# A change to a kernel

A Trainium2 kernel in raw Bass. Each change is traced through the code before it is run; then its result is given, and at the end why.

## The inputs

From the reference program:

~~~python
kernel_name = 'mk_perceiver_d2_seqx_r8_276f8c'
~~~

The reference program's inputs, by name, type and shape:

~~~text
x: float32 [8, 64, 512]
ctx_4096: float32 [8, 1601, 512]
L0_xattn_Wq: float32 [512, 4096]
L0_xattn_bq: float32 [4096]
L0_xattn_Wkv: float32 [512, 2048]
L0_xattn_bkv: float32 [2048]
L0_xattn_Wo: float32 [4096, 512]
L0_xattn_bo: float32 [512]
L0_attn_W_in: float32 [2048, 512]
L0_attn_conv_w: float32 [1024, 4]
L0_attn_conv_b: float32 [1024]
L0_attn_W_x: float32 [64, 1024]
L0_attn_W_dt: float32 [1024, 32]
L0_attn_b_dt: float32 [1024]
L0_attn_A_log: float32 [1024, 16]
L0_attn_D: float32 [1024]
L0_attn_W_out: float32 [512, 1024]
L0_ffn_weight: float32 [512, 512]
L0_ffn_bias: float32 [512]
L1_attn_wq: float32 [512, 512]
L1_attn_wk: float32 [512, 512]
L1_attn_wv: float32 [512, 512]
L1_attn_wo: float32 [512, 512]
L1_ffn_w_gate: float32 [8, 170, 64]
L1_ffn_w_up: float32 [8, 170, 64]
L1_ffn_w_down: float32 [8, 64, 170]
~~~

## The kernel

This version passes the check below. Parts that the changes do not touch are left out, as marked.

~~~python
from contextlib import ExitStack
import numpy as np
import concourse.bass as bass
from concourse import mybir
from concourse.alu_op_type import AluOpType as ALU
F32 = mybir.dt.float32
F32R = mybir.dt.float32r
ACT = mybir.ActivationFunctionType
AX_X = mybir.AxisListType.X
AX_XY = mybir.AxisListType.XY
P = 128
class Scope:
# ... lines 13 to 22 left out
    def sb(self, name, shape, dt=F32):
        return self.stack.enter_context(self.nc.sbuf_tensor(f"{self.name}_{name}", shape, dt))
    def ps(self, name, shape):
        return self.stack.enter_context(self.nc.psum_tensor(f"{self.name}_{name}", shape, F32))
    def sem(self, name):
        self.sems.append(self.nc.alloc_semaphore(f"{self.name}_{name}"))
        return self.sems[-1]
# ... lines 30 to 33 left out
def product(nc, out, left, right, first, last):
    nc.tensor.matmul(out, left[0], right[0], start=first, stop=False)
    nc.tensor.matmul(out, left[0], right[1], start=False, stop=False)
    return nc.tensor.matmul(out, left[1], right[0], start=False, stop=last)
# ... lines 38 to 44 left out
        _, _, KC, self.S = ctx_t.shape
# ... lines 46 to 69 left out
class EarlyWeights:
    def __init__(self, nc, scope, wk, wv):
        self.nc, self.wk, self.wv = nc, wk, wv
        _, _, KC, D = wk.shape
# ... lines 74 to 95 left out
class OutputInputs:
    def __init__(self, scope, context, early, o_dram, wo):
        B, _, _, GL = o_dram.shape
        G, H = wo.shape[2:]
# ... lines 100 to 109 left out
def cross_attention(nc, context, early, following, wk, wv, bk, bv, ident, ones, q_dram, o_dram):
    B, _, KC, S = context.ctx_t.shape
    NKV = wk.shape[0]
    D = wk.shape[3]
    NQ = q_dram.shape[3]
    NU = NQ // P
    SE, TILES = context.SE, context.TILES
    NC = -(-S // P)
# ... lines 118 to 142 left out
    with Scope(nc, "xa") as sc:
# ... lines 144 to 149 left out
        v_hi, v_lo = sc.sb("v_hi", [P, NC, 2 * D], F32R), sc.sb("v_lo", [P, NC, 2 * D], F32R)
        st = sc.sb("st", [P, 2, NG, NQ, 2])
        pt_hi, pt_lo = sc.sb("pt_hi", [P, NC, NQ], F32R), sc.sb("pt_lo", [P, NC, NQ], F32R)
        mx, sums = sc.sb("mx", [P, 2, NQ]), sc.sb("sums", [P, 2, NQ])
        sum_hi, sum_lo = sc.sb("sum_hi", [P, NQ], F32R), sc.sb("sum_lo", [P, NQ], F32R)
        nmx = sc.sb("nmx", [P, NU])
        diag, ones_r = sc.sb("diag", [P, NQ], F32R), sc.sb("ones_r", [P, P], F32R)
        rden = sc.sb("rden", [P, NQ])
        o_sb = sc.sb("o_sb", [P, 2, NQ])
# ... lines 159 to 162 left out
        o_ps = sc.ps("o_ps", [P, 2, 512])
# ... lines 164 to 177 left out
        o_full, sum_full, rden_set, on_set, o_free = (
            sc.sem(n) for n in ("o_full", "sum_full", "rden_set", "on_set", "o_free"))
# ... lines 180 to 186 left out
        def by_chunk(t, p):
# ... lines 188 to 190 left out
            return t[0:rows(NC - 1), NC - 1:NC, :].unsqueeze(2)
        def d_ps(j, alone=False):
            if alone:
                return m_ps[:, 0, :]
            return o_ps[:, j % 2, NQ:2 * NQ]
# ... lines 196 to 200 left out
        def _(sp):
# ... lines 202 to 209 left out
            def store(b, j):
                sp.wait_ge(o_free, unit(b, j) + 1)
                apart(sp, passed_sp)
                sp.dma_start(o_dram[b, j], o_sb[:, j % 2]).then_inc(o_out[j % 2], 16)
# ... lines 214 to 242 left out
        def _(pool):
# ... lines 244 to 271 left out
            def low(b, j, start=0):
                for p in range(start, NP):
                    pool.wait_ge(hi_set, unit(b, j) * NP + p + 1)
                    nc.gpsimd.tensor_tensor(by_chunk(pt_lo, p), scored(j, p).rearrange("p g q c -> p g c q"),
                                            by_chunk(pt_hi, p).bitcast(F32), ALU.subtract).then_inc(lo_set, 1)
# ... lines 277 to 298 left out
        def _(pe):
            def key_tile(b, j, t):
# ... lines 301 to 308 left out
                for kc in range(KC):
                    end = product(nc, kv_ps[:, n % 2, 0:w],
# ... lines 311 to 313 left out
            def value_tile(b, j, g):
# ... lines 315 to 318 left out
                for c in range(2 * g, min(2 * g + 2, NC)):
                    for kc in range(KC):
                        s = slice(c * P, c * P + rows(c))
                        o = (c % 2) * 2 * D
                        end = product(nc, kv_ps[0:rows(c), n % 2, o:o + 2 * D],
# ... lines 324 to 326 left out
            def scores(b, j):
                pe.wait_ge(q_split, unit(b, j) + 1)
                seen = -1
                for g in range(NG):
                    pe.wait_ge(s_free, free_before(b, j, g))
                    for c in range(2 * g, min(2 * g + 2, NC)):
# ... lines 333 to 337 left out
                        s = slice(c * P, c * P + r)
                        o = (c % 2) * NQ
                        end = product(nc, s_ps[0:r, g % NSLOT, o:o + NQ], (k_hi[:, s], k_lo[:, s]),
                                      (q_hi[:, j % 2], q_lo[:, j % 2]), True, True)
                    end.then_inc(s_full, 1)
            def turn_maxima(b, j):
                pe.wait_ge(mx_set, unit(b, j) + 1)
                for u in range(NU):
# ... lines 346 to 354 left out
            def attend(b, j, between=None, alone=False):
                pe.wait_ge(on_set, unit(b, j) + 1)
                pe.wait_ge(kv_free, b * KV_TILES + value_at(j) + NG + 2)
                d = slice((j % 2) * D, (j % 2 + 1) * D)
                for p, (a, z) in enumerate(PIECES):
# ... lines 360 to 367 left out
                    for c in range(2 * a, min(2 * z, NC)):
                        r = rows(c)
                        end = product(nc, o_ps[:, j % 2, 0:NQ], (v_hi[0:r, c, d], v_lo[0:r, c, d]),
                                      (pt_hi[0:r, c], pt_lo[0:r, c]), c == 0, c == NC - 1)
                    if alone and p == 1:
                        denominators(b, j, True).then_inc(sum_full, 1)
                if alone:
                    end.then_inc(o_full, 1)
                else:
                    denominators(b, j).then_inc(o_full, 1)
# ... lines 378 to 403 left out
        def _(act):
            def key_tile(b, j, t):
# ... lines 406 to 408 left out
                nc.scalar.activation(k_hi[:, c:c + w], kv_ps[:, n % 2, 0:w], ACT.Identity,
                                     bias=bk_sb[:, j % NKV:j % NKV + 1]).then_inc(kv_hi, 1)
            def value_tile(b, j, g):
# ... lines 412 to 415 left out
                nc.scalar.activation(v_hi[0:r, 2 * g:2 * g + m, :],
# ... lines 417 to 426 left out
            def diagonal(b, j):
                act.wait_ge(nmx_set, unit(b, j) + 1)
                for u in range(NU):
                    end = nc.scalar.activation(diag[:, u * P:(u + 1) * P], ident[:, :], ACT.Copy, scale=nmx[:, u:u + 1])
                end.then_inc(diag_set, 1)
            def exponential(b, j, p):
                t = scored(j, p)
                act.wait_ge(sub_set, unit(b, j) * NP + p + 1)
                nc.scalar.activation(t, t, ACT.Exp, scale=SCALE).then_inc(exp_set, 1)
            def high(b, j, p):
                act.wait_ge(exp_set, unit(b, j) * NP + p + 1)
                act.wait_ge(o_full, unit(b, j) + 1)
                nc.scalar.activation(by_chunk(pt_hi, p), scored(j, p).rearrange("p g q c -> p g c q"),
                                     ACT.Copy).then_inc(hi_set, 1)
            def sum_high(b, j):
                n = unit(b, j)
                act.wait_ge(sum_set, n + 1)
                if n > 0:
                    act.wait_ge(o_full, n + 1)
                nc.scalar.activation(sum_hi[:, :], sums[:, 1, :], ACT.Copy).then_inc(sum_hi_set, 1)
            def with_bias(b, j):
                act.wait_ge(on_set, unit(b, j) + 3)
                nc.scalar.activation(o_sb[:, j % 2], o_sb[:, j % 2], ACT.Identity,
                                     bias=bv_sb[:, j:j + 1]).then_inc(o_free, 1)
# ... lines 451 to 509 left out
        def _(dve):
# ... lines 511 to 517 left out
            def value_tile(b, j, g):
# ... lines 519 to 522 left out
                nc.vector.tensor_tensor(v_lo[0:r, 2 * g:2 * g + m, :],
                                        kv_ps[0:r, n % 2, 0:m * 2 * D].rearrange("p (c d) -> p c d", c=m),
                                        v_hi[0:r, 2 * g:2 * g + m, :].bitcast(F32),
# ... lines 526 to 545 left out
            def negated(b, j):
                dve.wait_ge(mt_full, unit(b, j) + 1)
                nc.vector.tensor_reduce(nmx[:, :], m_ps[:, 0, :].rearrange("p (u k) -> p u k", u=NU), AX_X, ALU.max,
                                        negate=True).then_inc(nmx_set, 1)
            def shifted(b, j, p):
# ... lines 551 to 553 left out
                nc.vector.tensor_tensor(t, t, m_ps[0:r, 1, :].unsqueeze(1).unsqueeze(3).broadcast_to([r, g, q, m]),
# ... lines 555 to 572 left out
            def low(b, j, p):
                dve.wait_ge(hi_set, unit(b, j) * NP + p + 1)
                nc.vector.tensor_tensor(by_chunk(pt_lo, p), scored(j, p).rearrange("p g q c -> p g c q"),
                                        by_chunk(pt_hi, p).bitcast(F32), ALU.subtract).then_inc(lo_dve, 1)
            def normalise(b, j, alone=False):
# ... lines 578 to 580 left out
                else:
                    dve.wait_ge(o_full, n + 2)
                nc.vector.reciprocal(rden[:, :], d_ps(j, alone)).then_inc(rden_set, 1)
                dve.wait_ge(rden_set, n + 1)
                if alone:
                    dve.wait_ge(o_full, n + 2)
                dve.wait_ge(o_out[j % 2], (b * (NKV // 2) + j // 2 + 1) * 16)
                nc.vector.tensor_tensor(o_sb[:, j % 2], o_ps[:, j % 2, 0:NQ], rden[:, :], ALU.mult).then_inc(on_set, 1)
            def first():
# ... lines 590 to 592 left out
                dve.sem_inc(o_full, 1)
# ... lines 594 to 640 left out
    def __init__(self, eng, sem, start=0):
        self.eng, self.sem, self.count = eng, sem, start
# ... lines 643 to 646 left out
def layernorm_transposed(nc, name, x_sb, xt_hi, xt_lo, ident, load=None, prepare=None, eps=1e-5, batches=None):
    _, RT, H = x_sb.shape
    KC = H // P
    with Scope(nc, name) as sc:
# ... lines 651 to 678 left out
        def _(dve):
            step = Chain(dve, own)
            nc.vector.memset(eps_sb[:, :], eps).then_inc(eps_set, 1)
            def inverse(r):
                dve.wait_ge(std_set, r + 1)
                nc.vector.reciprocal(rstd[:, r:r + 1], std[:, r:r + 1]).then_inc(rstd_set, 1)
# ... lines 685 to 697 left out
        def _(act):
            act.wait_ge(eps_set, 1)
            nc.scalar.activation(first[:, :], eps_sb[:, :], ACT.Sqrt)
            for r in range(RT):
                act.wait_ge(var_set, r + 1)
                nc.scalar.activation(std[:, r:r + 1], mv[:, r, 1:2], ACT.Sqrt, bias=eps_sb[:, 0:1]).then_inc(std_set, 1)
# ... lines 704 to 713 left out
class RowNorm:
    def __init__(self, nc, scope, x_sb, xt_hi, xt_lo, ident, t_ps, eps=1e-5):
        self.nc, self.x_sb, self.xt_hi, self.xt_lo, self.ident, self.t_ps, self.eps = (
            nc, x_sb, xt_hi, xt_lo, ident, t_ps, eps)
        _, RT, H = x_sb.shape
        self.RT, self.KC = RT, H // P
# ... lines 720 to 737 left out
    def scaled(self, dve, r):
        dve.wait_ge(self.std_set, r + 1)
        self.nc.vector.reciprocal(self.rstd[:, r:r + 1], self.std[:, r:r + 1]).then_inc(self.rstd_set, 1)
# ... lines 741 to 750 left out
    def deviation(self, act, r):
        act.wait_ge(self.var_set, r + 1)
        self.nc.scalar.activation(self.std[:, r:r + 1], self.mv[:, r, 1:2], ACT.Sqrt,
                                  bias=self.eps_sb[:, 0:1]).then_inc(self.std_set, 1)
# ... lines 755 to 767 left out
def queries(nc, x_sb, ident, xt_hi, xt_lo, wq, bq, q_dram, context, early):
    NKV, _, KC, GD = wq.shape
    D = P
    G = GD // D
    B = q_dram.shape[0]
    R = xt_hi.shape[2]
    with Scope(nc, "q") as sc:
# ... lines 775 to 809 left out
        def evacuate(act, j0, i):
            act.wait_ge(q_out[i], (j0 + 2) * 8)
            for g in range(G):
                n = (j0 + i) * G + g
                act.wait_ge(q_full, n + 1 + 2 * G)
                nc.scalar.activation(q_sb[:, i, :, g, :], q_ps[:, g, :].rearrange("p (b l) -> p b l", b=B),
                                     ACT.Identity, bias=bq_sb[:, bass.ds(n, 1)]).then_inc(q_set, 1)
# ... lines 817 to 846 left out
        def _(pe):
            pe.sem_inc(q_full, 2 * G)
            pe.sem_inc(q_set, G)
            with pe.Fori(0, NKV // 2) as h:
                j0 = 2 * h
                for i in range(2):
                    pe.wait_ge(w_lo_set, j0 + i + 1)
                    for g in range(G):
                        pe.wait_ge(q_set, (j0 + i) * G + g + 1)
                        for k in range(KC):
                            end = product(nc, q_ps[:, g, :],
# ... lines 858 to 860 left out
def attention_output(nc, x_sb, early, o_dram, wo, bo):
    B, NKV, D, GL = o_dram.shape
    G, H = wo.shape[2:]
    L = GL // G
    RT = B * L // P
    with Scope(nc, "wo") as sc:
# ... lines 867 to 871 left out
        ps = sc.ps("ps", [P, RT, 512])
# ... lines 873 to 883 left out
        def _(sp):
            sp.dma_start(bo_sb[:, :], bo.rearrange("(a n) -> a n", a=1).broadcast_to([P, H])).then_inc(bias_in, 16)
# ... lines 886 to 925 left out
        def _(pe):
            pe.sem_inc(used, 2)
            def pair(j0, first, last):
                for i in range(2):
                    for g in range(G):
                        pe.wait_ge(lo_set, (j0 + i + 2) * G + g + 1)
                        for r in range(RT):
                            rs = slice(r * P, (r + 1) * P)
                            end_of_all = last and i == 1 and g == G - 1
                            end = product(nc, ps[:, r, :], (o_hi[:, i, g, rs], o_lo[:, i, g, rs]),
# ... lines 936 to 945 left out
def mamba_project(nc, x_sb, ident, xt_hi, xt_lo, w_in, conv_w, conv_b, w_x, u_sb, gate_sb, ssm_sb, B):
    DC, _, _, KC, _ = w_in.shape
# ... lines 948 to 950 left out
    RT = R // P
    L = R // B
    with Scope(nc, "mp") as sc:
# ... lines 954 to 990 left out
        def _(pe):
            def ssm(c):
# ... lines 993 to 995 left out
                for r in range(RT):
                    rs = slice(r * P, (r + 1) * P)
                    end = product(nc, ssm_ps[:, r, 0:N], (u_hi[:, c % 2, rs], u_lo[:, c % 2, rs]),
                                  (wx_hi[:, c, :], wx_lo[:, c, :]), c == 0, c == DC - 1)
                end.then_inc(ssm_full, 1)
            for c in range(DC):
                pe.wait_ge(w_lo_set, c + 1)
                for part in range(2):
                    if c >= 2:
                        pe.wait_ge((x_read, gate_read)[part], c - 1)
                    for k in range(KC):
                        end = product(nc, xg_ps[:, 2 * (c % 2) + part, :],
# ... lines 1008 to 1084 left out
def mamba_parameters(nc, ssm_sb, u_sb, w_dt, b_dt, a_log, d_skip, ident, b_all, b_diag, c_all, dt_sb, dtu, a_sb, dk, work,
                     bc_dram, b_in, c_in, eps=1e-6):
    _, RT, N = ssm_sb.shape
# ... lines 1088 to 1090 left out
    with Scope(nc, "mr") as sc:
# ... lines 1092 to 1105 left out
        d_full, d_abs, d_read, e_set, ln_set, dt_set, scan_in, a_exp, a_set = (
            sc.sem(n) for n in ("d_full", "d_abs", "d_read", "e_set", "ln_set", "dt_set", "scan_in", "a_exp", "a_set"))
# ... lines 1108 to 1110 left out
        def _(sp):
# ... lines 1112 to 1119 left out
            for h in range(NS // HN):
                for at, (t, sem) in enumerate(((b_all, b_in), (c_all, c_in))):
# ... lines 1122 to 1125 left out
                    src = bc_dram[n:n + HN].rearrange("(a n) r -> a n r", a=1).broadcast_to([P, HN, R])
# ... lines 1127 to 1146 left out
        def _(dve):
# ... lines 1148 to 1154 left out
            step(nc.vector.reciprocal(ms[:, :, :], ms[:, :, :]))
            for i, (a, n) in enumerate(segments):
                for to in ((0, RANK) if i == 0 else (RANK + a,)):
                    nc.vector.tensor_tensor(nrm[:, :, to:to + n], ssm_sb[:, :, a:a + n],
                                            ms[:, :, i:i + 1].broadcast_to([P, RT, n]), ALU.mult).then_inc(nrm_set, 1)
# ... lines 1160 to 1175 left out
        def _(pe):
# ... lines 1177 to 1182 left out
            for c in range(DC):
                if c >= 4:
                    pe.wait_ge(d_read, c - 3)
                cs = slice(c * P, (c + 1) * P)
                nc.tensor.matmul(d_ps[:, c % 4, :], wd_hi[:, cs], n_both[:, :], start=True, stop=False)
                nc.tensor.matmul(d_ps[:, c % 4, :], wd_lo[:, cs], n_both[0:RANK, :], start=False, stop=True).then_inc(d_full, 1)
        @block.scalar
        def _(act):
            act.wait_ge(ms_set, 3)
            nc.scalar.activation(ms[:, :, :], ms[:, :, :], ACT.Sqrt, bias=eps_sb[:, 0:1]).then_inc(std_set, 1)
# ... lines 1193 to 1195 left out
            for c in range(DC):
                act.wait_ge(d_full, c + 1)
                nc.scalar.activation(dt_sb[:, c, :], d_ps[:, c % 4, :], ACT.Abs, bias=bd[:, c:c + 1]).then_inc(d_abs, 1)
            for c in range(DC):
                act.wait_ge(d_abs, c + 1)
                nc.scalar.activation(dt_sb[:, c, :], dt_sb[:, c, :], ACT.Exp, scale=-1.0).then_inc(e_set, 1)
            for c in range(DC):
                act.wait_ge(e_set, c + 1)
                nc.scalar.activation(dt_sb[:, c, :], dt_sb[:, c, :], ACT.Ln, bias=1.0).then_inc(ln_set, 1)
            act.wait_ge(scan_in, 32)
            nc.scalar.activation(a_sb[:, :, :], a_sb[:, :, :], ACT.Exp).then_inc(a_exp, 1)
def mamba_scan(nc, u_sb, gate_sb, b_all, b_diag, c_all, b_in, c_in, dt_sb, dtu, a_sb, dk, d_bu, h_c, w_out, wo_raw, ident):
    DC, R = dt_sb.shape[1:]
    NS = c_all.shape[1]
    RT = b_diag.shape[2]
    DB, HN, B, L = d_bu.shape[1:]
    NH = NS // HN
    HC = h_c.shape[1]
# ... lines 1214 to 1228 left out
    with Scope(nc, "ms") as sc:
# ... lines 1230 to 1255 left out
        def _(act):
            def decay(i):
# ... lines 1258 to 1266 left out
                for n in range(HN):
                    end = nc.scalar.activation(out[:, n, :, 1:L],
                                               dt_sb[:, c, :].rearrange("p (b l) -> p b l", b=B)[:, :, 1:L],
                                               ACT.Exp, scale=a_sb[:, c, h * HN + n:h * HN + n + 1])
# ... lines 1271 to 1288 left out
        def _(pool):
# ... lines 1290 to 1296 left out
            def outputs(i):
# ... lines 1298 to 1301 left out
                nc.gpsimd.tensor_tensor(by_state(h_c, i % HC), by_state(h_c, i % HC),
                                        c_all[:, h * HN:(h + 1) * HN, :], ALU.mult).then_inc(hc_pool, 1)
            nc.gpsimd.memset(zero[:, :, :, :], 0.0).then_inc(zero_set, 1)
            for i in range(STEPS):
                c, h = divmod(i, NH)
                if not turned(i):
# ... lines 1308 to 1314 left out
                    nc.gpsimd.tensor_tensor(by_state(d_bu, i % DB), b_all[:, at:at + HN, :],
                                            dtu[:, c % 2, :].unsqueeze(1).broadcast_to([P, HN, R]),
# ... lines 1317 to 1327 left out
        def _(dve):
            def output(c):
                dve.wait_ge(y_full, NH * (c + 1))
                nc.vector.scalar_tensor_tensor(out=u_sb[:, c, :], in0=u_sb[:, c, :], scalar=dk[:, c:c + 1],
                                               in1=y_ps[:, c % 2, :], op0=ALU.mult, op1=ALU.add).then_inc(y_out, 1)
            for i in range(STEPS + 1):
                if i < STEPS:
# ... lines 1335 to 1342 left out
                    if pooled(i) and i >= HC:
                        dve.wait_ge(y_full, i - HC + 1)
                    nc.vector.tensor_tensor_scan(flat(h_c, i % HC) if pooled(i) else h_ps[i % DA][:, :],
                                                 decays, inputs, 0.0, ALU.mult, ALU.add).then_inc(h_set, 1)
                    if h == NH // 2 and c > 0:
                        output(c - 1)
                if i > 0 and not pooled(i - 1):
# ... lines 1350 to 1352 left out
                    if at >= HC:
                        dve.wait_ge(y_full, at - HC + 1)
                    if at < NH:
                        dve.wait_ge(c_in[h], 16)
                    nc.vector.tensor_tensor(by_state(h_c, at % HC), h_ps[at % DA][:, :].rearrange("p (n r) -> p n r", n=HN),
                                            c_all[:, h * HN:(h + 1) * HN, :], ALU.mult).then_inc(hc_dve, 1)
            output(DC - 1)
# ... lines 1360 to 1363 left out
        def _(pe):
# ... lines 1365 to 1381 left out
            def outputs(i):
# ... lines 1383 to 1389 left out
                for n in range(HN):
                    end = nc.tensor.matmul(y_ps[:, c % 2, :], ident[:, :], by_state(h_c, i % HC)[:, n, :],
# ... lines 1392 to 1403 left out
def mamba_output(nc, x_sb, y_sb, raw, following):
    DC, R = y_sb.shape[1:]
    H = raw.shape[2]
    RT = R // P
    with Scope(nc, "mo") as sc:
        w_hi, w_lo = sc.sb("w_hi", [P, DC, H], F32R), sc.sb("w_lo", [P, DC, H], F32R)
        y_hi, y_lo = sc.sb("y_hi", [P, DC, R], F32R), sc.sb("y_lo", [P, DC, R], F32R)
        ps = sc.ps("ps", [P, RT, 512])
# ... lines 1412 to 1434 left out
        def _(pe):
            for c in range(DC):
                pe.wait_ge(lo_set, c + 1)
                for r in range(RT):
                    rs = slice(r * P, (r + 1) * P)
                    end = product(nc, ps[:, r, :], (y_hi[:, c, rs], y_lo[:, c, rs]), (w_hi[:, c, :], w_lo[:, c, :]),
# ... lines 1441 to 1443 left out
def mamba(nc, x_sb, ident, B, w_in, conv_w, conv_b, w_x, w_dt, b_dt, a_log, d_skip, w_out,
          following):
    RT = x_sb.shape[1]
    H = x_sb.shape[2]
# ... lines 1448 to 1474 left out
class TernaryWeights:
    def __init__(self, nc, scope, w, bias):
        self.nc, self.w, self.bias = nc, w, bias
        KC, H = w.shape[1:]
# ... lines 1479 to 1503 left out
    def finish(self, dve, bank, step):
# ... lines 1505 to 1509 left out
        step(nc.vector.reciprocal(scale[:, :], tot[:, 0:1]))
        step(nc.vector.scalar_tensor_tensor(out=scale[:, :], in0=scale[:, :], scalar=tot[:, 1:2], in1=few[:, :],
                                            op0=ALU.mult, op1=ALU.add))
def ternary_linear(nc, x_sb, xt_hi, xt_lo, weights, ones):
    KC, H = weights.w.shape[1:]
    R = xt_hi.shape[2]
    RT = R // P
    with Scope(nc, "tl") as sc:
        tot_ps = sc.ps("tot_ps", [P, 512])
        ps = sc.ps("ps", [P, RT, 512])
        bias_sb = sc.sb("bias", [P, H])
# ... lines 1521 to 1523 left out
        def _(sp):
            bias = weights.bias.rearrange("(a n) -> a n", a=1).broadcast_to([P, H])
            sp.dma_start(bias_sb[:, :], bias).then_inc(bias_in, 16)
# ... lines 1527 to 1538 left out
        def _(pe):
            weights.totals(pe, tot_ps, ones)
            for r in range(RT):
                rs = slice(r * P, (r + 1) * P)
# ... lines 1543 to 1547 left out
def context_attention(nc, x_sb, xt, ctx, ident):
    B, S, H = ctx.shape
    KC, L = xt.shape[1], xt.shape[4]
    BR = P // L
    SE = S + S % 2
    NC = -(-S // P)
# ... lines 1554 to 1566 left out
    PARTS = [slice(0, 2), slice(2, 3), slice(3, KC)]
# ... lines 1568 to 1578 left out
    def place(b):
        r, at = divmod(b, BR)
        return slice(at * L, (at + 1) * L), r
    with Scope(nc, "ca") as sc:
# ... lines 1583 to 1594 left out
        layernorm_transposed(nc, "ca_ln", x_sb, xt[:, :, :, 0], xt[:, :, :, 1], ident, load_first, batches=BR)
# ... lines 1596 to 1599 left out
        rden = sc.sb("rden", [P, BR])
# ... lines 1601 to 1609 left out
        pv_done, rden_set, x_part, c_free, lo_last, part_set = (
            sc.sem(n) for n in ("pv_done", "rden_set", "x_part", "c_free", "lo_last", "part_set"))
# ... lines 1612 to 1652 left out
        def _(pe):
# ... lines 1654 to 1663 left out
            def score_part(b, t, part):
# ... lines 1665 to 1669 left out
                for k in range(KC)[PARTS[part]]:
                    def both():
                        return nc.tensor.matmul(s_ps[:, t % 2, 0:w], xt[:, k, b].rearrange("p i l -> p (i l)"),
                                                t_hi[:, k, c:c + w], start=k == 0, stop=k == KC - 1)
                    if k == 0:
                        both()
                    nc.tensor.matmul(s_ps[0:L, t % 2, 0:w], xt[:, k, b, 0], t_lo[:, k, c:c + w],
                                     start=False, stop=False)
                    if k > 0:
                        end = both()
                if part == len(PARTS) - 1:
                    end.then_inc(s_full, 1)
            def pv(b, c):
# ... lines 1683 to 1693 left out
                def both():
                    return nc.tensor.matmul(c_ps[:, :], pt[0:r, c].rearrange("p i l -> p (i l)"), n_hi[0:r, c, :],
                                            start=c == 0, stop=c == NC - 1)
                if c == 0:
                    both()
                end = nc.tensor.matmul(c_ps[0:L, :], pt[0:r, c, 0, :], n_lo[0:r, c, :], start=False, stop=False)
                if c > 0:
                    end = both()
# ... lines 1702 to 1746 left out
        def _(act):
# ... lines 1748 to 1754 left out
            def step(b, has1, has2):
# ... lines 1756 to 1767 left out
                if has1:
                    act.wait_ge(nmax_set, b + 2)
                    nc.scalar.activation(prob[:, 0:S], prob[:, 0:S], ACT.Exp, bias=nmax[:, 0:1],
                                         accum_out=den[:, :]).then_inc(exp_set, 1)
# ... lines 1772 to 1785 left out
        def _(dve):
# ... lines 1787 to 1808 left out
            def inverse(b):
                p, _ = place(b)
                dve.wait_ge(exp_set, b + 1)
                nc.vector.reciprocal(rden[p, b % BR:b % BR + 1], den[:, :]).then_inc(rden_set, 1)
            def residual(b):
                p, r = place(b)
                dve.wait_ge(pv_done, b * NG + NG)
                dve.wait_ge(rden_set, b + 1)
                for part in range(2):
                    if part:
                        dve.wait_ge(x_part, b + 1)
                    end = nc.vector.scalar_tensor_tensor(
                        out=x_sb[p, r, :], in0=c_ps[part * L:(part + 1) * L, :], scalar=rden[p, b % BR:b % BR + 1],
# ... lines 1822 to 1861 left out
class OctonionWeights:
# ... lines 1863 to 1867 left out
        KC = given["sign_in"].shape[1]
        self.O, self.D8, self.KC, self.MAIN = O, D8, KC, given["w_down"].shape[0]
# ... lines 1870 to 1912 left out
    def magnitude(self, act, spare, i):
# ... lines 1914 to 1920 left out
        self.nc.scalar.activation(spare[:, 0:w.shape[1]], w, ACT.Abs,
                                  accum_out=self.part[:, i:i + 1]).then_inc(self.part_set, 1)
# ... lines 1923 to 1942 left out
    def permuted(self, eng, out, src, sign, mask):
        n = out.shape[2]
        if mask == 0:
            return eng.tensor_tensor(out, src, sign.unsqueeze(2).broadcast_to([out.shape[0], 8, n]), ALU.mult)
# ... lines 1947 to 1949 left out
        for v in range(8):
# ... lines 1951 to 1953 left out
            to = (slice(None), *(x if b else slice(None) for x, b in zip(v, bits)))
            frm = (slice(None), *(1 - x if b else slice(None) for x, b in zip(v, bits)))
            sg = g[to]
            end = eng.tensor_tensor(o[to], s[frm], sg.unsqueeze(len(sg.shape)).broadcast_to([*sg.shape, n]), ALU.mult)
# ... lines 1958 to 1979 left out
def self_attention(nc, x_sb, xt_hi, xt_lo, w_qkv, w_o, rotary, head_mask, causal, ident, ones, B, NH, weights):
    RT, H = x_sb.shape[1:]
    KC = H // P
    R = RT * P
    L = R // B
    BR = P // L
    HD = H // NH
    HC = P // HD
    HP = P // L
    SCALE = float(HD) ** -0.5
    with Scope(nc, "sa") as top:
        qz_hi, qz_lo = (t[:, 0:RT * KC * BR * P].rearrange("p (r k b c) -> p r k b c", r=RT, k=KC, b=BR)
                        for t in weights.tern)
        kt_hi, kt_lo = (top.sb(n, [P, RT, KC, P], F32R) for n in ("kt_hi", "kt_lo"))
        v_hi, v_lo = (top.sb(n, [P, B, H], F32R) for n in ("v_hi", "v_lo"))
        hm, cm = top.sb("hm", [P, HC]), top.sb("cm", [P, L])
        with Scope(nc, "sa1") as sc:
# ... lines 1997 to 2014 left out
            xd = sc.sb("xd", [P, 2, 2, KC, HP, L], F32R)
# ... lines 2016 to 2021 left out
            units = [(i, r) for r in range(RT) for i in range(2)]
            def of_part(t, h):
                return t[h * L:(h + 1) * L].rearrange("p (m h d) -> p m h d", h=HP, d=HD)[:, :, h]
# ... lines 2025 to 2029 left out
            def _(pool):
                nc.gpsimd.memset(qz_hi[:, :, :, :, :].bitcast(F32), 0.0).then_inc(zero_set, 1)
                nc.gpsimd.memset(qz_lo[:, :, :, :, :].bitcast(F32), 0.0).then_inc(zero_set, 1)
                nc.gpsimd.memset(v_hi[:, :, :].bitcast(F32), 0.0).then_inc(zero_set, 1)
                nc.gpsimd.memset(v_lo[:, :, :].bitcast(F32), 0.0).then_inc(zero_set, 1)
                for b in range(B):
                    if b >= 2:
                        pool.wait_ge(v_full, b - 1)
                    for i, t in enumerate((xt_hi, xt_lo)):
                        nc.gpsimd.tensor_scalar(xd[:, b % 2, i], t[:, :, b * L:(b + 1) * L].bitcast(F32).unsqueeze(2)
                                                .broadcast_to([P, KC, HP, L]), 1.0, 1.0,
                                                ALU.mult, ALU.mult).then_inc(xd_set, 1)
            @block.tensor
            def _(pe):
# ... lines 2044 to 2051 left out
                for n, (i, r) in enumerate(units):
# ... lines 2053 to 2055 left out
                    for k in range(KC):
                        rs = slice(r * P, (r + 1) * P)
                        end = product(nc, p_ps[:, n % 2, :], (xt_hi[:, k, rs], xt_lo[:, k, rs]),
# ... lines 2059 to 2062 left out
                transposes(len(units) - 1)
                pe.wait_ge(w_lo_set, 3)
                for b in range(B):
# ... lines 2066 to 2068 left out
                    for k in range(KC):
                        rows = [xd[:, b % 2, i, k].rearrange("p h l -> p (h l)") for i in range(2)]
                        end = product(nc, v_ps[:, b % 2, :], rows,
                                      (w_hi[:, 2, k, :], w_lo[:, 2, k, :]), k == 0, k == KC - 1)
                    end.then_inc(v_full, 1)
            def turned(n, bank):
                i, r = units[n]
                if i:
                    return [(kt_hi[:, r], kt_lo[:, r], bank.rearrange("p (k c) -> p k c", k=KC))]
                v = bank.rearrange("p (k b l) -> p b k l", k=KC, b=BR)
                return [(qz_hi[:, r, :, b, b * L:(b + 1) * L], qz_lo[:, r, :, b, b * L:(b + 1) * L], v[:, b])
                        for b in range(BR)]
            @block.scalar
            def _(act):
# ... lines 2083 to 2092 left out
                for n in range(len(units)):
# ... lines 2094 to 2100 left out
                high(len(units) - 1)
                act.wait_ge(zero_set, 4)
                for b in range(B):
                    act.wait_ge(v_full, b + 1)
                    for h in range(HP):
                        end = nc.scalar.activation(of_part(v_hi[:, b, :], h), of_part(v_ps[:, b % 2, :], h), ACT.Copy)
                    end.then_inc(v_hi_set, 1)
            @block.vector
            def _(dve):
# ... lines 2110 to 2119 left out
                for n in range(len(units)):
# ... lines 2121 to 2128 left out
                    nc.vector.scalar_tensor_tensor(out=out[:, 1], in0=src[:, 0], scalar=rot[:, 1:2], in1=a[:, 1],
                                                   op0=ALU.mult, op1=ALU.add).then_inc(r_set, 1)
                    if n > 0:
                        low_part(n - 1)
                low_part(len(units) - 1)
                for b in range(B):
                    dve.wait_ge(v_hi_set, b + 1)
                    for h in range(HP):
                        end = nc.vector.tensor_tensor(of_part(v_lo[:, b, :], h), of_part(v_ps[:, b % 2, :], h),
                                                      of_part(v_hi[:, b, :], h).bitcast(F32), ALU.subtract)
                    end.then_inc(v_free, 1)
        o_sb = top.sb("o_sb", [P, RT, H])
        weights.place(top)
        wo_hi, wo_lo = top.sb("wo_hi", [P, KC, H], F32R), top.sb("wo_lo", [P, KC, H], F32R)
        with Scope(nc, "sa2") as sc:
# ... lines 2144 to 2158 stand in the diff
            block = sc.block()
            units = [(r, c) for r in range(RT) for c in range(KC)]
            NU = len(units)
            HA = HC // 2
            def of_batches(kt, n):
                r, c = units[n]
                return kt[:, r, c, :].rearrange("p (b l) -> p b l", b=BR).bitcast(F32)
            def blocks(eng, out, kt, n, a):
                for b in range(BR):
                    end = eng.tensor_tensor(out[:, n % 2, b, a:a + HA], of_batches(kt, n)[:, b].unsqueeze(1)
                                            .broadcast_to([P, HA, L]),
                                            hm[:, a:a + HA].unsqueeze(2).broadcast_to([P, HA, L]), ALU.mult)
                return end
            @block.sync
            def _(sp):
                sp.dma_start(wo_raw[:, :, :], w_o).then_inc(wo_in, 16)
                weights.load(sp)
            @block.gpsimd
            def _(pool):
                for n in range(NU):
                    if n >= 2:
# ... lines 2180 to 2185 stand in the diff
                        k = n - 4
                        pool.wait_ge(wo_hi_set, k + 1)
                        nc.gpsimd.tensor_tensor(wo_lo[:, k, :], wo_raw[:, k, :], wo_hi[:, k, :].bitcast(F32),
                                                ALU.subtract).then_inc(wo_lo_set, 1)
            @block.tensor
            def _(pe):
                def scores(n):
                    r, c = units[n]
                    pe.wait_ge(kb_act, n + 1)
                    pe.wait_ge(kb_pool, n + 1)
                    pe.wait_ge(kb_dve, n + 1)
                    if n >= 2:
                        pe.wait_ge(s_read, n - 1)
                    for b in range(BR):
                        end = product(nc, s_ps[:, n % 2, :], (qz_hi[:, r, c, b, :], qz_lo[:, r, c, b, :]),
                                      (kb_hi[:, n % 2, b].rearrange("p h l -> p (h l)"),
                                       kb_lo[:, n % 2, b].rearrange("p h l -> p (h l)")), b == 0, b == BR - 1)
                    end.then_inc(s_full, 1)
                def attend(n):
                    r, c = units[n]
                    pe.wait_ge(e_set, n + 1)
                    if n >= 2:
                        pe.wait_ge(t_lo_set, n - 1)
                    for i in range(HC // HP):
                        end = nc.tensor.transpose(t_ps[:, n % 2, i * P:(i + 1) * P],
                                                  s_sb[:, n % NS, i * HP:(i + 1) * HP, :].rearrange("p h l -> p (h l)"),
                                                  ident[:, :])
                    end.then_inc(t_full, 1)
# ... lines 2214 to 2227 stand in the diff
                    if n + 1 < NU:
                        scores(n + 1)
                    if 1 <= n <= NU:
                        attend(n - 1)
                    if n >= 2:
                        values(n - 2)
                    if n == NU:
                        pe.wait_ge(s_read, NU - 1)
                        weights.totals(pe, s_ps[:, NU % 2, :], ones)
            def high(act, n):
                act.wait_ge(t_full, n + 1)
                if n >= 2:
                    act.wait_ge(o_full, n - 1)
                nc.scalar.activation(pt_hi[:, n % 2].rearrange("p i c -> p (i c)"), t_ps[:, n % 2, :],
                                     ACT.Copy).then_inc(t_hi_set, 1)
            @block.scalar
            def _(act):
                def masked(n):
                    if n >= 2:
                        act.wait_ge(s_full, n - 1)
                    for h in range(HA):
                        end = nc.scalar.activation(kb_hi[:, n % 2, :, h, :], of_batches(kt_hi, n), ACT.Copy,
                                                   scale=hm[:, h:h + 1])
                    end.then_inc(kb_act, 1)
                masked(0)
                for n in range(NU):
# ... lines 2254 to 2265 stand in the diff
                    if 3 <= n < 3 + KC:
                        act.wait_ge(wo_in, 16)
                        nc.scalar.activation(wo_hi[:, n - 3, :], wo_raw[:, n - 3, :], ACT.Copy).then_inc(wo_hi_set, 1)
                    if NU - 6 <= n < NU - 2:
                        act.wait_ge(wo_lo_set, KC)
                        weights.magnitude(act, wo_raw[:, :, :].rearrange("p k h -> p (k h)"), n - NU + 6)
                high(act, NU - 1)
            @block.vector
            def _(dve):
                def softmax(n):
                    s = s_sb[:, n % NS]
                    dve.wait_ge(s_full, n + 1)
                    if n >= NS:
                        dve.wait_ge(t_full, n - NS + 1)
                    ins = nc.vector.scalar_tensor_tensor(
                        out=s, in0=s_ps[:, n % 2, :].rearrange("p (h l) -> p h l", h=HC), scalar=SCALE,
                        in1=cm[:, :].unsqueeze(1).broadcast_to([P, HC, L]), op0=ALU.mult, op1=ALU.add)
# ... lines 2283 to 2306 stand in the diff
                    if n + 1 < NU:
                        if n >= 1:
                            dve.wait_ge(s_full, n)
# ... lines 2310 to 2322 stand in the diff
            t_ps = sc.ps("t_ps", [P, RT, 512])
            ps = sc.ps("ps", [P, RT, 512])
            spare = sc.sb("spare", [P, weights.WIDEST])
            t_full, hi_set, lo_set, done = (sc.sem(n) for n in ("t_full", "hi_set", "lo_set", "done"))
            norm = RowNorm(nc, sc, x_sb, xt_hi, xt_lo, ident, t_ps)
            block = sc.block()
            @block.gpsimd
            def _(pool):
                pool.wait_ge(weights.sign_in_set, 48)
                pool.wait_ge(weights.up_tern, 1)
                weights.spread(nc.gpsimd, 1)
                weights.spread_left(nc.gpsimd, 1)
            @block.tensor
            def _(pe):
                def project(r):
                    pe.wait_ge(lo_set, r + 1)
                    rs = slice(r * P, (r + 1) * P)
                    for k in range(KC):
                        end = product(nc, ps[:, r, :], (ot_hi[:, k, rs], ot_lo[:, k, rs]),
                                      (wo_hi[:, k, :], wo_lo[:, k, :]), k == 0, k == KC - 1)
                    end.then_inc(done, 1)
                for r in range(RT):
                    for k in range(KC):
                        ks = slice(k * P, (k + 1) * P)
                        end = nc.tensor.transpose(t_ps[:, r, ks], o_sb[:, r, ks], ident[:, :])
# ... lines 2348 to 2375 left out
            def _(dve):
                step = Chain(dve, weights.own_up)
                def low(r):
                    dve.wait_ge(hi_set, r + 1)
                    rs = slice(r * P, (r + 1) * P)
# ... lines 2381 to 2408 left out
def octonion_ffn(nc, x_sb, xt_hi, xt_lo, weights):
    RT, H = x_sb.shape[1:]
    KC, FC, width, scale = weights.KC, weights.FC, weights.width, weights.scale
    R = RT * P
    with Scope(nc, "fo") as sc:
# ... lines 2414 to 2418 left out
        ps = sc.ps("ps", [P, RT, 512])
# ... lines 2420 to 2426 left out
        def _(pe):
            def down(c):
# ... lines 2429 to 2431 left out
                for r in range(RT):
                    rs = slice(r * P, (r + 1) * P)
# ... lines 2434 to 2510 left out
def attention_constants(L, HD):
    step = np.arange(P) % L
    angle = step.astype(np.float32)
    return {
        "rotary": np.stack([np.cos(angle), np.sin(angle), -np.sin(angle)], 1),
        "head_mask": (np.arange(P)[:, None] // HD == np.arange(P // HD)).astype(np.float32),
# ... lines 2517 to 2528 left out
def perceiver(nc, x, ctx, ctx_t, identity, xa, ma, fl, sa, of, out):
    B = ctx.shape[0]
    _, RT, H = x.shape
# ... lines 2532 to 2536 left out
    with Scope(nc, "all") as sc:
# ... lines 2538 to 2561 left out
        with Scope(nc, "fl") as s:
            ternary = TernaryWeights(nc, s, fl["w"], fl["bias"])
# ... lines 2564 to 2579 left out
def kernel(**inputs):
# ... lines 2581 to 2589 left out
    B, L, H = i["x"].shape
    S = i["ctx_4096"].shape[1]
    NKV, D, NH = 8, 128, 32
# ... lines 2593 to 2610 left out
    groups = {
# ... lines 2612 to 2632 left out
        "fl": {"w": rows(i["L0_ffn_weight"].T), "bias": lay(i["L0_ffn_bias"])},
# ... lines 2634 to 2638 left out
        "of": {
# ... lines 2640 to 2644 left out
            "sign_down": lay(np.broadcast_to(sign, (P, 8, 8))),
# ... lines 2646 to 2665 left out
~~~

## The check

Each version is built for the chip and then run in the instruction-level simulator with its race detector on. The run must end, and the outputs must be finite and agree with the reference within bounds. A version can fail by a data race, a semaphore race, a deadlock, NaN or inf, wrong values, a read of memory that it has not written, or a refusal by the build. The simulator fills memory that was never written with NaN and refuses most reads of bytes that still belong to an earlier tile.

## Change 1, to the kernel above

~~~diff
--- before.py
+++ after.py
@@ -2144,15 +2144,17 @@
             kb_hi, kb_lo = (sc.sb(n, [P, 2, BR, HC, L], F32R) for n in ("kb_hi", "kb_lo"))
             NS = 3
             s_sb = sc.sb("s_sb", [P, NS, HC, L])
-            nmx, sm = sc.sb("nmx", [P, 2, HC]), sc.sb("sm", [P, 2, HC])
-            rden = sc.sb("rden", [P, 2, KC, HC])
+            nmx, rden = sc.sb("nmx", [P, 2, HC]), sc.sb("rden", [P, HC])
+            head_sum = sc.sb("head_sum", [P, HP], F32R)
+            NO = 4
             pt_hi, pt_lo = (sc.sb(n, [P, 2, HC // HP, P], F32R) for n in ("pt_hi", "pt_lo"))
             s_ps = sc.ps("s_ps", [P, 2, 512])
             t_ps = sc.ps("t_ps", [P, 2, 512])
-            o_ps = sc.ps("o_ps", [P, 2, KC, BR, P])
+            o_ps = sc.ps("o_ps", [P, NO, 512])
             kb_act, kb_pool, kb_dve, s_full, s_read, d_set, e_set, rden_set, t_full, t_hi_set, t_lo_set = (
                 sc.sem(n) for n in ("kb_act", "kb_pool", "kb_dve", "s_full", "s_read", "d_set", "e_set", "rden_set",
                                     "t_full", "t_hi_set", "t_lo_set"))
+            sum_zero, sum_ones = sc.sem("sum_zero"), sc.sem("sum_ones")
             o_full, o_free = sc.sem("o_full"), sc.sem("o_free")
             wo_in, wo_hi_set, wo_lo_set = sc.sem("wo_in"), sc.sem("wo_hi_set"), sc.sem("wo_lo_set")
             wo_raw = sc.sb("wo_raw", [P, KC, H])
@@ -2180,6 +2182,12 @@
                         pool.wait_ge(s_full, n - 1)
                     blocks(nc.gpsimd, kb_hi, kt_hi, n, HA)
                     blocks(nc.gpsimd, kb_lo, kt_lo, n, 0).then_inc(kb_pool, 1)
+                    if n == 0:
+                        nc.gpsimd.memset(head_sum[:, :].bitcast(F32), 0.0).then_inc(sum_zero, 1)
+                        pool.wait_ge(sum_zero, 1)
+                        for h in range(HP):
+                            nc.gpsimd.memset(head_sum[h * L:(h + 1) * L, h:h + 1].bitcast(F32), 1.0).then_inc(sum_ones, 1)
+                        pool.wait_ge(sum_ones, HP)
                     if n == 1:
                         weights.zero(nc.gpsimd)
                     if 4 <= n < 4 + KC:
@@ -2214,14 +2222,20 @@
                 def values(n):
                     r, c = units[n]
                     pe.wait_ge(t_lo_set, n + 1)
-                    if c == 0 and r > 1:
-                        pe.wait_ge(o_free, r - 1)
+                    if n == 0:
+                        pe.wait_ge(sum_ones, HP)
+                    if n >= NO:
+                        pe.wait_ge(o_free, n - NO + 1)
+                    both = slice(r * BR, (r + 1) * BR)
+                    out = o_ps[:, n % NO, 0:BR * P].rearrange("p (b d) -> p b d", b=BR)
                     for i in range(HC // HP):
                         os = slice(i * HP * HD, (i + 1) * HP * HD)
                         cs = slice(c * P + i * HP * HD, c * P + (i + 1) * HP * HD)
-                        both = slice(r * BR, (r + 1) * BR)
-                        end = product(nc, o_ps[:, r % 2, c, :, os], (pt_hi[:, n % 2, i, :], pt_lo[:, n % 2, i, :]),
-                                      (v_hi[:, both, cs], v_lo[:, both, cs]), True, True)
+                        product(nc, out[:, :, os], (pt_hi[:, n % 2, i, :], pt_lo[:, n % 2, i, :]),
+                                (v_hi[:, both, cs], v_lo[:, both, cs]), True, True)
+                        total = o_ps[:, n % NO, BR * P + i * HP:BR * P + (i + 1) * HP]
+                        nc.tensor.matmul(total, pt_hi[:, n % 2, i, :], head_sum[:, :], start=True, stop=False)
+                        end = nc.tensor.matmul(total, pt_lo[:, n % 2, i, :], head_sum[:, :], start=False, stop=True)
                     end.then_inc(o_full, 1)
                 scores(0)
                 for n in range(NU + 2):
@@ -2254,12 +2268,9 @@
                     if n + 1 < NU:
                         masked(n + 1)
                     act.wait_ge(d_set, n + 1)
-                    if n >= 2:
-                        act.wait_ge(rden_set, n - 1)
                     for h in range(HC):
                         s = s_sb[:, n % NS, h, :]
-                        end = nc.scalar.activation(s, s, ACT.Exp, bias=nmx[:, n % 2, h:h + 1],
-                                                   accum_out=sm[:, n % 2, h:h + 1])
+                        end = nc.scalar.activation(s, s, ACT.Exp, bias=nmx[:, n % 2, h:h + 1])
                     end.then_inc(e_set, 1)
                     if n > 0:
                         high(act, n - 1)
@@ -2283,24 +2294,22 @@
                     ins.then_inc(s_read, 1)
                     dve.wait_ge(s_read, n + 1)
                     nc.vector.tensor_reduce(nmx[:, n % 2, :], s, AX_X, ALU.max, negate=True).then_inc(d_set, 1)
-                def divisors(n):
-                    r, c = units[n]
-                    dve.wait_ge(e_set, n + 1)
-                    nc.vector.reciprocal(rden[:, r % 2, c, :], sm[:, n % 2, :]).then_inc(rden_set, 1)
                 def low(n):
                     dve.wait_ge(t_hi_set, n + 1)
                     nc.vector.tensor_tensor(pt_lo[:, n % 2].rearrange("p i c -> p (i c)"), t_ps[:, n % 2, :],
                                             pt_hi[:, n % 2].rearrange("p i c -> p (i c)").bitcast(F32),
                                             ALU.subtract).then_inc(t_lo_set, 1)
-                def output(r):
-                    dve.wait_ge(o_full, (r + 1) * KC)
-                    dve.wait_ge(rden_set, (r + 1) * KC)
+                def output(n):
+                    r, c = units[n]
+                    dve.wait_ge(o_full, n + 1)
+                    nc.vector.reciprocal(rden[:, :], o_ps[:, n % NO, BR * P:BR * P + HC]).then_inc(rden_set, 1)
+                    dve.wait_ge(rden_set, n + 1)
                     for b in range(BR):
                         ls = slice(b * L, (b + 1) * L)
                         end = nc.vector.tensor_tensor(
-                            o_sb[ls, r, :].rearrange("p (c h d) -> p c h d", c=KC, d=HD),
-                            o_ps[ls, r % 2, :, b, :].rearrange("p c (h d) -> p c h d", d=HD),
-                            rden[ls, r % 2].unsqueeze(3).broadcast_to([L, KC, HC, HD]), ALU.mult)
+                            o_sb[ls, r, c * P:(c + 1) * P].rearrange("p (h d) -> p h d", d=HD),
+                            o_ps[ls, n % NO, b * P:(b + 1) * P].rearrange("p (h d) -> p h d", d=HD),
+                            rden[ls, :].unsqueeze(2).broadcast_to([L, HC, HD]), ALU.mult)
                     end.then_inc(o_free, 1)
                 blocks(nc.vector, kb_lo, kt_lo, 0, HA).then_inc(kb_dve, 1)
                 for n in range(NU + 2):
@@ -2310,13 +2319,11 @@
                         blocks(nc.vector, kb_lo, kt_lo, n + 1, HA).then_inc(kb_dve, 1)
                     if n < NU:
                         softmax(n)
-                    if n > KC and n % KC == 2 % KC:
-                        output(n // KC - 1)
-                    if 1 <= n <= NU:
-                        divisors(n - 1)
-                    if n >= 2:
+                    if 2 <= n:
                         low(n - 2)
-                output(RT - 1)
+                    if n >= 3:
+                        output(n - 3)
+                output(NU - 1)
                 weights.scales(dve, s_ps[:, NU % 2, :])
         with Scope(nc, "sa3") as sc:
             ot_hi, ot_lo = sc.sb("ot_hi", [P, KC, R], F32R), sc.sb("ot_lo", [P, KC, R], F32R)
~~~

### Trace

1. The diff, in its order.
 - Allocation: `sm` goes; `rden` becomes `[P, HC]`; `head_sum` `[P, HP]` F32R is new; `NO = 4`; `o_ps` becomes `[P, NO, 512]`; semaphores `sum_zero` and `sum_ones` are new.
 - Pool: three kinds of step at n == 0 (a zero memset, HP memsets of 1.0, two waits).
 - PE `values`: output bank `n % NO`, two extra matmuls per i into columns from `BR * P`, new `o_free` wait, `sum_ones` wait.
 - ACT: the exp loses `accum_out` and the `rden_set` wait.
 - DVE: `divisors` and its `e_set` wait go; `output` runs per unit with a reciprocal from PSUM.
 - DVE loop: `low(n - 2)`, then `output(n - 3)`, and `output(NU - 1)` at the end.

2. Sizes. The `ps` tiles of `[P, RT, 512]` hold H columns, so H = 512, KC = 4, HD = 16 and HC = 8. `t_ps` slots hold HC // HP * P = 512 columns, so HP = 2, L = 64, BR = 2. NU = 4 * RT. The old `o_ps` was 2*4*2*128*4 = 8192 bytes, four banks; the new one is 4*2048 = 8192 bytes. With `s_ps` and `t_ps` at two banks each, the eight banks are used as before. SBUF shrinks: `sm` 64 bytes and 224 of `rden` go, 8 come.

3. `head_sum`: who writes it before the first read? Pool memsets all of it to 0, waits `sum_zero` >= 1, then writes `head_sum[0:64, 0:1]` and `head_sum[64:128, 1:2]` with 1.0, each adding 1 to `sum_ones`. PE waits `sum_ones` >= 2 before `values(0)`. Both increments are needed for that value, so no other increment can meet it. Start partitions 0 and 64 in SBUF suit Pool. The F32 bitcast on an F32R tile is the form `v_hi` gets in `sa1`, and its untouched zeros are fed to matmuls. 1.0 needs no rounding.

4. Do the sums mean the same as the old `accum_out`? `pt_hi[:, slot, i, :]` has partitions (h, l) for heads 2i and 2i+1, and columns of queries. The product with `head_sum` gives, per query, the sum over l for each of the two heads. It lands at 256 + 2i and 256 + 2i + 1, i = 0..3, hence 256..263, in head order. `output` reads `BR * P:BR * P + HC`, the same eight columns. High plus low part gives the exp value again nearly to fp32. Units match the multiply: head h of unit c scales d columns h*16..h*16+15.

5. PSUM groups within one bank. For i = 0 the product writes `out[:, :, 0:32]` in three matmuls, the first with `start=True`; then `total` opens with `start=True` and closes. The Trainium skill's PSUM page says such a start clears the bits of the whole bank on the written quadrants but not the data. Does any open group lose its bits? The order is product complete, total complete, next i; no group is open when another starts. The bytes of i = 0 stay for the reader. Columns 0..255 and 256..263 fit in 512; the moving operand has N = 2, even, and `total` starts at a multiple of 8 bytes. Shapes agree: stationary `[128, 128]`, moving `[128, 2]`, output `[128, 2]`.

6. Slot reuse in `o_ps`. `values(4)` waits `o_free` >= 1, which `output(0)` gives on its last multiply. The reciprocal of `output(0)` came earlier and was waited on by `rden_set` >= 1. `values(5)` waits for 2, and `values(NU-1)` for NU - 4. Readers of bank n % 4 are thus through before PE writes it. While DVE reads bank n, PE may write n+1 to n+3 only, which are other banks.

7. `pt_hi` and `pt_lo` reuse. `high(n)` waits `o_full` >= n - 1, that is `values(n - 2)`. `o_full` still grows by one per unit, now on the last sum matmul, so both the product and the sum reads are covered by PE program order. `low(n)` follows `t_hi_set` >= n + 1 and inherits that wait.

8. The removed `divisors(n)` carried `dve.wait_ge(e_set, n + 1)`. Did that guard `nmx`? `softmax(n)` overwrites `nmx[:, n % 2]`, read by the exps of unit n - 2. Formerly `divisors(n - 2)` in trip n - 1 closed this. The remaining chain, for n = 2: `softmax(2)` waits `s_full` >= 3; `scores(2)` waited `kb_act` >= 3; `masked(2)` is issued in ACT trip 1, after the exps of unit 0 in trip 0. The Trainium skill's PSUM page calls the ScalarE queue strict FIFO, and the passing `end.then_inc` after eight exps already rests on that engine's order. For n = 7, `masked(7)` is in trip 6, after exp(5) in trip 5. The chain holds for every n, so `nmx` stays guarded.

9. The removed ACT wait on `rden_set` guarded `sm`, which is gone. `s_sb` slot n % 3 is still guarded by `t_full` >= n - 2 in `softmax`, and `attend` waits `e_set`. Nothing else is left bare.

10. `rden` is now one buffer. `reciprocal` to multiply is closed by `rden_set` >= n + 1. Next reciprocal against the previous multiply: at the end, `output(NU-2)` is followed directly by `output(NU-1)`, whose `o_full` wait does not name the multiply. This is a write after an earlier read on one engine. The VectorE page states that the next op does not start until the pipe empties, and its warning concerns read after write only. The earlier multiply has consumed its operands by then.

11. Deadlock, middle trip n = 5. DVE: `blocks(6)`, `softmax(5)`, `low(3)` needs `high(3)` from ACT trip 4, which needs `attend(3)` in PE trip 4 and `o_full` >= 2. Then `output(2)` needs `values(2)` in PE trip 4, which needs `low(2)` from DVE trip 4. PE trip 4 starts with `scores(5)`, needing `kb_dve` >= 6, issued in DVE trip 4. No back edge. First trips: `low(0)` at n = 2, `output(0)` at n = 3; `values(4)` in PE trip 6 needs `output(0)` from DVE trip 3. Last: `low(NU-1)` and `output(NU-2)` at n = NU + 1, then `output(NU-1)` on `o_full` >= NU, given by `values(NU-1)`. Pool waits only on its own memsets.

12. Operands of `output`: `o_ps[ls, ...]` and `rden[ls, :]` both start at partition 0 or 64, one in PSUM and one in SBUF; shape `[64, 8, 16]` on all three. Over c = 0..3, two halves and all r, `o_sb` is filled entirely.

13. Forecast: no fault is met. The riskiest change is the lost `e_set` wait before `nmx` is rewritten; the `kb_act` wait in `scores(n)`, seen by DVE through `s_full`, closes it. A small doubt remains over the single `rden` buffer and the two-column F32R matmul.

Verdict before the run: it passes the check (chance of passing: 88 in 100).

### Result

The version failed with a data race.

~~~text
RaceCondition: Single-core race (core 0)
WRITE(sa2_rden) without proper synchronization with prior op READ(sa2_rden) which is DVE instruction #2130, but this WRITE is only synchronized with DVE instructions through #2129.
Prior Instruction I-32627 : DVE TensorTensor wait:S[sa2_rden_set]>=13 out=[dt.float32@sa_o_sb_set+1536:[[2048, 64], [1, 128]]] in=[dt.float32@sa2_o_ps_set:[[2048, 64], [1, 128]], dt.float32@sa2_rden_set:[[8, 64], [1, 8], [0, 16]]] op=AluOpType.mult 
Current Instruction I-32632 : DVE Reciprocal wait:S[sa2_o_full]>=14 out=[dt.float32@sa2_rden_set:[[8, 128], [1, 8]]] in=[dt.float32@sa2_o_ps_set+768:[[2048, 128], [1, 8]]]  update:S[sa2_rden_set]++1
~~~

## Trying a fix

The message gives two DVE instructions. The prior read is the first multiply (`b = 0`) of `output(12)`: it waits `rden_set` >= 13 and writes `o_sb` at 1536, r = 3, c = 0. The current write is the reciprocal of `output(13)`, which waits `o_full` >= 14. That count proves DVE only through `low(13)`, which is issued before `output(12)`, so it says nothing of multiply 12. With NU = 16, `softmax(15)` in DVE trip 15 waits `s_read` before `output(12)`; trip 16 has no softmax, so no own-engine completion wait lies between. Up to that point the `s_read` wait hid the hazard. The change set it off by shrinking `rden` to one buffer; step 10 took queue order as enough. A repair that keeps one `rden` buffer must await the previous multiplies. `o_free` >= n does so in every trip, the last two outputs included, and keeps one buffer.

~~~diff
--- before.py
+++ after.py
@@ -2303,4 +2303,6 @@
                     r, c = units[n]
                     dve.wait_ge(o_full, n + 1)
+                    if n > 0:
+                        dve.wait_ge(o_free, n)
                     nc.vector.reciprocal(rden[:, :], o_ps[:, n % NO, BR * P:BR * P + HC]).then_inc(rden_set, 1)
                     dve.wait_ge(rden_set, n + 1)
~~~

Each output adds one to `o_free` on its last multiply, so before reciprocal n the value n means that all earlier readers of `rden` have finished. The wait cannot deadlock, because its increments come from earlier DVE instructions. It adds no memory and leaves PE's counts alone. The remaining risk is a fault after the reported point, in the last outputs or in `weights.scales`, whose body is left out; printed waits suggest none. Chance of passing: 93 in 100.

The patched version passed the check.

The pass confirms that `o_free` >= n before the reciprocal removes the race and brings no deadlock; the patched version was not run on a chip. It cures the fault with one real wait and keeps the single `rden`. By the held model a chip already orders the bare pairs, so the wait is there for the check. Through `output(12)` the wait adds no order beyond `s_read`; it matters for `output(13)` to `output(15)`. No other printed place needs mending.

## Why change 1 failed

The deciding rule is the checker's: a DVE write needs an observed completion of the earlier DVE read, and issue order alone does not count. Before the change, `rden` had a slot per `r % 2` and per c, and softmax waits on `s_read` lay between two uses of the same bytes.

On a chip the VectorE page's held model covers the failing order: the second multiply starts at partition 64 and `low(14)` at 0, so each is held until earlier Vector instructions finish. Only the checker objects (not run on a chip).

The trace in hindsight. Step 10 found the single buffer and closed it wrongly: "The VectorE page states that the next op does not start until the pipe empties". The same passage adds that a next op that is not held starts earlier, and the checker counts only observed completions. The kernel itself puts `dve.wait_ge(s_read, n + 1)` and `dve.wait_ge(rden_set, n + 1)` between dependent DVE instructions.

Step 10 also named only `output(NU-2)` and `output(NU-1)`. The first bare pair is `output(12)` and `output(13)`. Listing the DVE self-waits between successive outputs in trips 15, 16 and 17 would have shown it.

Step 13 ranked the lost `e_set` wait as riskiest and left `rden` as a small doubt. The patched version also runs without that wait and passes, which agrees with step 8. Its forecast that no fault is met was false.

Step 11 ends with "Pool waits only on its own memsets". That holds for the added waits alone: Pool also waits on `s_full` and `wo_hi_set`, and these waits are not new and did not decide the result.

To carry over. When a change gives a buffer fewer slots, so that its bytes are rewritten sooner, find the wait that observes the previous reader, on the same engine too, and repeat the search in the drain trips where a guarded stage such as `softmax` no longer runs.
